# A change to a kernel

A Trainium2 kernel in raw Bass. Each change is traced through the code before it is run; then its result is given, and at the end why.

## The inputs

From the reference program:

~~~python
kernel_name = 'mk_flamingo_gated_d1_seqx_r4_28e059'
~~~

The reference program's inputs, by name, type and shape:

~~~text
x: float32 [16, 256, 512]
ctx_2048: float32 [16, 256, 512]
g_xattn: float32 [1]
g_ffn: float32 [1]
L0_xattn_time_decay: float32 [512]
L0_xattn_time_first: float32 [512]
L0_ffn_router: float32 [512, 8]
L0_ffn_w_up_gate: float32 [8, 512, 704]
L0_ffn_w_down: float32 [8, 352, 512]
L0_ffn_shared_w_up_gate: float32 [512, 2816]
L0_ffn_shared_w_down: float32 [1408, 512]
~~~

## The kernel

This version passes the check below. Parts that the changes do not touch are left out, as marked.

~~~python
from collections import namedtuple
from contextlib import ExitStack
import concourse.bass as bass
from concourse import mybir
F32, F16, U32 = mybir.dt.float32, mybir.dt.float16, mybir.dt.uint32
ALU, ACT, AX = mybir.AluOpType, mybir.ActivationFunctionType, mybir.AxisListType
P = 128
BATCH, STEPS, D = 16, 256, 512
KT = D // P
TILES = BATCH * STEPS // P
UNITS = BATCH
UT = STEPS // P
UN = UT * P
GT = 4
GROUPS = TILES // GT
NTOK = TILES * P
SEG = P + 1
E, TOPK, I, J = 8, 2, 352, 1408
CAP = -(-(NTOK * TOPK * 5) // (E * 4))
ET = CAP // P
CH = 256
EC = CAP // CH
IT = -(-I // P)
IM = [min(P, I - P * m) for m in range(IT)]
# ... lines 25 to 29 left out
WCH = 2 * KT + IT
# ... lines 31 to 33 left out
FIRST_HELD = UNITS - HELD
# ... lines 35 to 63 left out
class Unit(namedtuple("Unit", "n i")):
# ... lines 65 to 74 left out
    def fixed(self):
        return isinstance(self.n, int)
    def shift(self, d):
        return Unit(self.n, self.i + d)
    def exists(self):
        return not self.fixed or 0 <= self.v < UNITS
# ... lines 81 to 94 left out
            if o % JT == s and u.shift(-(o // JT)).exists()]
def key(u, s):
    return (u.v, s) if u.fixed else None
def build(nc, x, ctx_in, g_x, g_f, t_decay, t_first, router, w_ug, w_dn, s_ug, s_dn, out):
    es = ExitStack()
    with es:
        def sb(name, shape, dt):
            return es.enter_context(nc.sbuf_tensor(name, shape, dt))
        def pb(name, shape):
# ... lines 104 to 110 stand in the diff
        wreg = sb("wreg", [P, JT * 3 * 1024], F16)
        HW = JT * 2 * UN
        hreg = sb("hreg", [P, 3 * HW], F16)
        xT = sb("xT", [P, 2, 2, KT, UN], F16)
        srng = sb("srng", [P, 3, UN], F32)
        wkv = sb("wkv", [P, 7700], F32)
        wsp = hreg[:, 2 * HW:2 * HW + 2 * (1024 + 3 * D)].bitcast(F32)
        sU = wreg[:, 0:JT * 2048].rearrange("p (m g h k c) -> p m g h k c", m=JT, g=2, h=2, k=KT)
        sD = wreg[:, JT * 2048:JT * 3072].rearrange("p (j h c) -> p j h c", j=JT, h=2)
        hh = hreg[:, :].rearrange("p (u j h t) -> p u j h t", u=3, j=JT, h=2)
        ust = ([acc[:, (16 + 2 * m) * D:(18 + 2 * m) * D] for m in range(8)] +
               [hreg[:, HW + 2048 * r:HW + 2048 * (r + 1)].bitcast(F32) for r in range(2)] + [wsp[:, 0:1024]])
        ust = [t.rearrange("p (g k c) -> p g k c", g=2, k=KT) for t in ust]
        dst = ([acc[:, (12 + j) * D:(13 + j) * D] for j in range(4)] +
               [acc[:, (8 + j) * D:(9 + j) * D] for j in range(4)] +
               [wsp[:, 1024 + D * j:1024 + D * (j + 1)] for j in range(3)])
        at = [0]
        def carve(words):
            a = wkv[:, at[0]:at[0] + words]
            at[0] += words
            return a
        ctxb = [carve(D) for _ in range(2)]
        kbuf = carve(D)
        ek = carve(D)
        scan_in = carve(2 * KT * SEG).rearrange("p (n k s) -> p n k s", n=2, k=KT)
        scan_out = carve(2 * KT * SEG).rearrange("p (n k s) -> p n k s", n=2, k=KT)
        nd = carve(2 * D).rearrange("p (n k t) -> p n k t", n=2, k=KT)
        decay = carve(KT * SEG).rearrange("p (k s) -> p k s", k=KT)
        xln = [carve(D) for _ in range(2)]
        x16 = [carve(D).bitcast(F16) for _ in range(2)]
        assert at[0] == 7700
        UW = 2 * 2 * KT * I
        EW = UW + IT * 2 * D
        ebuf = [wkv[:, 0:EW // 2].bitcast(F16), acc[:, 0:EW // 2].bitcast(F16)]
        eU = [b[:, 0:UW].rearrange("p (g h k c) -> p g h k c", g=2, h=2, k=KT) for b in ebuf]
        eD = [b[:, UW:EW].rearrange("p (j h c) -> p j h c", j=IT, h=2) for b in ebuf]
        at[0] = EW // 2
# ... lines 148 to 154 stand in the diff
            fr[0] += words
# ... lines 156 to 162 stand in the diff
        didx = freed(E * ET).bitcast(U32)
        wslot = freed(E * ET)
        eidx = freed(4 * ET).bitcast(U32).rearrange("p (a b s) -> p a b s", a=2, b=2)
        assert fr[0] <= FIRST_HELD * UT * D
        tab_rows = srng[0:2 * KT, 1, 0:P]
        prefw = srng[:, 0, 0:2 * P].rearrange("p (m r) -> p m r", m=2)
        ident = sb("ident", [P, P], F32)
        pref = sb("pref", [P, 2, P], F16)
        iotae = sb("iotae", [P, E], F32)
# ... lines 172 to 174 left out
        rt_w = sb("rt_w", [P, 2, KT, E], F16)
# ... lines 176 to 192 left out
        ohs = sb("ohs", [P, GT, E], F16)
        ohx = sb("ohx", [P, GT + 1, E], F16)
# ... lines 195 to 200 left out
        zslot = hreg[0:E * ET // 2, 0:8 * P].bitcast(F32).rearrange("p (s n) -> p s n", n=2)
        PU = [pb(f"PU{r}", [P, 2 * UN]) for r in range(3)]
        PD = [pb(f"PD{r}", [P, 512]) for r in range(2)]
        PT = pb("PT", [P, 512])
        PR = pb("PR", [P, 512])
        PL = pb("PL", [P, 512])
        sp_waits = sem("sp_waits"); dve_waits = sem("dve_waits"); pool_waits = sem("pool_waits"); act_waits = sem("act_waits")
        tab_in = sem("tab_in"); tab_turned = sem("tab_turned")
        const_in = sem("const_in"); pmade = sem("pmade"); tabs = sem("tabs")
        exps = sem("exps"); consts = sem("consts"); rhi = sem("rhi"); rlo = sem("rlo")
        x_in = [[sem(f"x_in{p}{k}") for k in range(UT)] for p in range(2)]; v_in = [sem(f"v_in{r}") for r in range(2)]
        bn_done = [sem(f"bn{n}") for n in range(2)]; inv_done = [sem(f"inv{n}") for n in range(2)]
        k_norm = sem("k_norm"); k_turned = sem("k_turned"); v_turned = sem("v_turned"); v_used = sem("v_used")
        ek_ready = sem("ek_ready"); k2_ready = sem("k2_ready")
        d_used = sem("d_used"); scanned_d = sem("scanned_d"); summed_d = sem("summed_d"); nd_ready = sem("nd_ready")
# ... lines 216 to 222 stand in the diff
        wd_in = [sem(f"wd_in{r}") for r in range(JT)]
        wu_sc = sem("wu_sc"); wu_hi = sem("wu_hi"); wu_lo = sem("wu_lo")
        wd_sc = sem("wd_sc"); wd_hi = sem("wd_hi"); wd_lo = sem("wd_lo")
        up_ready = sem("up_ready"); silu_done = sem("silu_done"); h_ready = sem("h_ready")
        hhi_ready = sem("hhi_ready"); hlo_ready = sem("hlo_ready")
        down_ready = sem("down_ready"); down_added = sem("down_added")
        rsteps = sem("rsteps"); pos_ready = sem("pos_ready"); diff_ready = sem("diff_ready"); wexp_ready = sem("wexp_ready")
        tr_steps = sem("tr_steps")
# ... lines 231 to 238 stand in the diff
        ehhi_ready = sem("ehhi_ready"); ehlo_ready = sem("ehlo_ready")
        edown_ready = sem("edown_ready"); ostaged = sem("ostaged")
        rows_added = [sem(f"rows_added{r}") for r in range(2)]; stage_free = sem("stage_free"); moe_started = sem("moe_started")
        sums_in = sem("sums_in")
        combined = sem("combined"); out_stored = sem("out_stored")
        def acc_tile(c):
            return acc[:, bass.ds(c * D, D)]
        block = es.enter_context(nc.Block())
        x_rows, ctx_rows, out_rows = (t.rearrange("b t d -> (b t) d") for t in (x, ctx_in, out))
# ... lines 248 to 258 left out
        def _(sp):
            def wait_alone(s, v):
                sp.wait_ge(s, v)
                sp.sem_inc(sp_waits, 1)
            def load_x(u, k):
                c = u.tile(k)
                sp.dma_start(acc_tile(c), x_rows[bass.ds(c * P, P), :]).then_inc(x_in[u.par][k], 16)
            def load_ctx(c, r):
                sp.dma_start(ctxb[r], ctx_rows[bass.ds(c * P, P), :]).then_inc(v_in[r], 16)
            def load_u(m):
                for g in range(2):
                    sp.dma_start(ust[m][:, g], ug_v[:, g, m]).then_inc(wu_in[m], 16)
            def load_d(j):
                sp.dma_start(dst[j], dn_v[:, j]).then_inc(wd_in[j], 16)
            def turn_and_store(u, k):
                c = u.tile(k)
                wait_alone(xlo_ready, c + 1)
                if not (u.fixed and u.v < 2):
# ... lines 277 to 283 stand in the diff
                             acc[:, bass.ds(u.v * UT * D, UT * D)].rearrange("p (j d) -> p j d", j=UT)).then_inc(moe_started, 16)
            def unit(u, first=0):
                for s in range(first, JT):
                    if s == 1 and not (u.fixed and not 2 <= u.v < FIRST_HELD + 2):
                        start_sums(u.shift(-2))
                    for v, k in tiles_at("turn_v", u, s):
                        if v.shift(1).exists():
                            wait_alone(v_turned, v.tile(k) + 1)
                            load_ctx(v.tile(k) + 2, k)
                    for m in W_LOAD_AT.get(key(u, s), ()):
                        load_u(m)
                    for v, k in tiles_at("split_x", u, s):
                        turn_and_store(v, k)
                        if v.shift(2).exists():
                            if u.fixed and u.v in (1, 2):
                                sp.wait_ge(wd_lo, 5 if u.v == 1 and k == 0 else 6 if u.v == 1 else JT)
                                sp.wait_ge(wu_lo, JT)
# ... lines 301 to 303 left out
                    if key(u, s) == (0, 7):
                        sp.wait_ge(pmade, PMADE)
                        sp.dma_start(moe_d[NTOK - HTILES * P:NTOK + 2 * P, :].rearrange("(p a) (b c) -> p (a b) c", p=P, c=P),
# ... lines 307 to 318 left out
            with sp.Fori(*LOOP) as n:
                for i in range(2):
                    unit(Unit(n, i))
            for v in range(2 * LOOP[1], UNITS - 1):
                unit(Unit(0, v))
            def load_chunk(e, p, q):
                w = WCH * e + q
                r = (p + q) % 2
# ... lines 327 to 333 stand in the diff
                    sp.dma_start(wst[r][:, 0:I], src).then_inc(ew_in[r], 16)
                else:
# ... lines 336 to 349 stand in the diff
            sp.dma_start(sums, moe_d[held:NTOK, :].rearrange("(j p) d -> p j d", p=P)).then_inc(sums_in, 16)
            for lo in range(0, held, held // 2):
                sp.dma_start(out_rows[lo:lo + held // 2, :].rearrange("(p a) d -> p (a d)", p=P),
                             moe_d[lo:lo + held // 2, :].rearrange("(p a) d -> p (a d)", p=P)).then_inc(out_stored, 16)
            for c in range(FIRST_HELD * UT, TILES):
                sp.wait_ge(down_added, c + 1)
                sp.dma_start(out_rows[c * P:(c + 1) * P, :], acc[:, c * D:(c + 1) * D]).then_inc(out_stored, 16)
# ... lines 357 to 363 stand in the diff
            made_n = [0]
            def chain(ins):
                made_n[0] += 1
                ins.then_inc(pmade, 1)
                pool.wait_ge(pmade, made_n[0])
            chain(pool.memset(ident[:, :], 0.0))
            chain(pool.affine_select(out=ident[:, :], in_=ident[:, :], compare_op=ALU.not_equal, fill=1.0, base=0,
                                     pattern=[[-1, P]], channel_multiplier=1))
# ... lines 372 to 384 left out
            pool.iota(zslot[:, :, 0], pattern=[[1, 2 * P]], base=NTOK, channel_multiplier=0,
# ... lines 386 to 388 left out
            def wait_alone(s, v):
                pool.wait_ge(s, v)
                pool.sem_inc(pool_waits, 1)
            def inv_std(n, c):
                wait_alone(bn_done[n], 2 * c + 2)
                if not (isinstance(c, int) and c == 0):
# ... lines 395 to 401 left out
            def factors(c):
                first = isinstance(c, int) and c == 0
                if first:
# ... lines 405 to 407 left out
                if not first:
# ... lines 409 to 411 left out
                if not first:
# ... lines 413 to 422 left out
            def send_slots(r, t):
                if t == 0:
                    wait_alone(rsteps, r.end)
                for k in range(TOPK):
                    pool.indirect_dma_start(
                        out=slot_d, out_offset=bass.IndirectOffsetOnAxis(ap=sidx[:, 2 * t + k:2 * t + k + 1], axis=0),
                        in_=stw[:, k, t, :], in_offset=None).then_inc(slots_sent, 16)
            def split_up_lo(m):
                pool.wait_ge(wu_hi, m + 1)
                pool.tensor_tensor(sU[:, m, :, 1], ust[m], sU[:, m, :, 0], ALU.subtract).then_inc(wu_lo, 1)
            def split_down_lo(m):
                pool.wait_ge(wd_hi, m + 1)
                pool.tensor_tensor(sD[:, m, 1], dst[m], sD[:, m, 0], ALU.subtract).then_inc(wd_lo, 1)
            def unit(u, first=0):
                for s in range(first, JT):
# ... lines 438 to 451 left out
                    if u.par == 0 and s > 6 and not (u.fixed and (u.v < 2 or u.v == UNITS - 2)):
                        send_slots(group_route(u.half - 1), s - 7)
                    if u.fixed and u.v == UNITS - 3 and s > 8:
                        send_slots(group_route(u.half), s - 9)
                    if u.fixed and u.v == UNITS - 2 and s in (0, 2):
# ... lines 457 to 461 left out
            with pool.Fori(*LOOP) as n:
                for i in range(2):
                    unit(Unit(n, i))
            for v in range(2 * LOOP[1], UNITS - 1):
                unit(Unit(0, v))
            for r in LAST:
                for t in range(UT):
                    send_slots(r, t)
            pool.wait_ge(slots_sent, 16 * TOPK * TILES)
# ... lines 471 to 477 stand in the diff
            def take_indices(e, p):
# ... lines 479 to 491 stand in the diff
                    pool.sem_inc(stage_free, 1)
                for s in range(ET):
# ... lines 494 to 502 stand in the diff
                        in_=ostage[s % 2], in_offset=None, compute_op=ALU.add).then_inc(rows_added[s % 2], 16)
                    if s >= 1:
                        retire(s - 1)
# ... lines 506 to 512 stand in the diff
            expert(E - 2, 0)
            expert(E - 1, 1, last=True)
        @block.scalar
        def _(act):
            for n, t in enumerate((t_first, t_decay)):
                act.dma_start(tab_rows[n * KT:(n + 1) * KT, :], t.rearrange("(k c) -> k c", c=P)).then_inc(tab_in, 16)
            act.dma_start(gates[:, 0:1], g_x.partition_broadcast(P)).then_inc(const_in, 16)
            act.dma_start(gates[:, 1:2], g_f.partition_broadcast(P)).then_inc(const_in, 16)
            act.dma_start(rt_f[:, :, :], router.rearrange("(k p) e -> p k e", p=P)).then_inc(const_in, 16)
            act.wait_ge(consts, 2)
            act.activation(decay[:, :, 1], PR[:, KT:2 * KT], ACT.Exp).then_inc(exps, 1)
# ... lines 524 to 526 left out
            def wait_alone(s, v):
                act.wait_ge(s, v)
                act.sem_inc(act_waits, 1)
            def split_down_hi(m):
                act.wait_ge(wd_in[m], 16)
                act.activation(dst[m], dst[m], ACT.Copy, scale=WS).then_inc(wd_sc, 1)
                act.wait_ge(wd_sc, m + 1)
                act.activation(sD[:, m, 0], dst[m], ACT.Copy).then_inc(wd_hi, 1)
            def split_up_hi(m):
                act.wait_ge(wu_in[m], 32)
                act.activation(ust[m], ust[m], ACT.Copy, scale=WS).then_inc(wu_sc, 1)
                act.wait_ge(wu_sc, m + 1)
                act.activation(sU[:, m, :, 0], ust[m], ACT.Copy).then_inc(wu_hi, 1)
            def norm_k(c):
                if not (isinstance(c, int) and c == 0):
                    wait_alone(k_turned, c)
                wait_alone(inv_done[0], 3 * c + 3)
                act.activation(kbuf, acc_tile(c), ACT.Identity, bias=nmr[:, 0:1], scale=rstd[:, 0:1]).then_inc(k_norm, 1)
            def exp_k(c):
                act.wait_ge(k_turned, c + 1)
                if not (isinstance(c, int) and c == 0):
                    act.wait_ge(k2_ready, c)
                act.activation(ek, PT[:, :], ACT.Exp).then_inc(ek_ready, 1)
# ... lines 550 to 556 stand in the diff
                act.activation(x16[k][:, 0:D], acc_tile(c), ACT.Identity, bias=nmr[:, 1:2],
                               scale=rstd[:, 1:2]).then_inc(xhi_ready, 1)
            def gate_factors():
                act.wait_ge(const_in, 16 * 3)
                act.activation(gates[:, 2:4], gates[:, 0:2], ACT.Tanh).then_inc(exps, 1)
                act.activation(rt_w[:, 0], rt_f[:, :, :], ACT.Copy, scale=WS).then_inc(rhi, 1)
            def exp_diff(r):
                act.wait_ge(diff_ready, r.i + 1)
                act.activation(wexp[:, 1, 0:r.nt], wexp[:, 0, 0:r.nt], ACT.Exp, scale=1.0 / WS).then_inc(wexp_ready, 1)
# ... lines 566 to 573 left out
            def hidden_hi(u, m, buf):
                n = JT * u.v + m
                r = m % SP_N
                if m == 0:
                    if u.fixed and u.v == 0:
                        act.wait_ge(slots_zeroed, 16)
                    elif u.fixed and u.v == 1:
                        act.wait_ge(wu_lo, JT)
                    elif buf < 2:
# ... lines 583 to 587 left out
                act.activation(hh[:, buf, m, 0, :], srng[:, r, :], ACT.Copy).then_inc(hhi_ready, 1)
            def buf_of(u):
                return 2 if u.fixed and u.v == UNITS - 1 else u.par
            def unit(u, first=0, also=None):
                for s in range(first, JT):
# ... lines 593 to 600 left out
                    if u.fixed and u.v >= UNITS - 2:
                        if s == (6 if u.v == UNITS - 2 else 2):
                            exp_diff(LAST[u.par])
                    elif u.par == 1 and s == 7 and not (u.fixed and u.v < 0):
# ... lines 605 to 609 left out
                    if not (u.fixed and u.v < 0):
                        if s > 0:
                            hidden_hi(u, s - 1, buf_of(u))
                        elif not (u.fixed and u.v == 0):
# ... lines 614 to 620 left out
            with act.Fori(*LOOP) as n:
                for i in range(2):
                    unit(Unit(n, i))
            for v in range(2 * LOOP[1], UNITS - 1):
                unit(Unit(0, v))
            def weights_hi(e, p, q, half):
                r = (p + q) % 2
                act.wait_ge(ew_in[r], 16 * (WCH * half + (WCH * p + q) // 2 + 1))
                if q < 2 * KT:
                    act.activation(eU[p][:, q % 2, 0, q // 2], wst[r][:, 0:I], ACT.Copy, scale=WS).then_inc(ew_hi, 1)
# ... lines 631 to 645 stand in the diff
                r = (p + j + m) % 2
                M = IM[m]
                act.wait_ge(eup_ready, n + 1)
                if not (isinstance(e, int) and n < 2):
                    act.wait_ge(ehlo_ready, n - 1)
                act.activation(esr[r][0:M, :], PU[r][0:M, 0:CH], ACT.Silu, scale=1.0 / WS).then_inc(esilu_done, 1)
                act.wait_ge(eh_ready, n + 1)
                act.activation(eh[0:M, (p + j) % 2, m, 0, :], esr[r][0:M, :], ACT.Copy).then_inc(ehhi_ready, 1)
            def stage_out(e, p, j):
                cc = EC * e + j
                for t in range(2):
                    act.wait_ge(edown_ready, 2 * cc + t + 1)
                    act.wait_ge(stage_free, 2 * cc + t + 1)
                    act.activation(ostage[t], PD[t][:, :], ACT.Copy, scale=wslot[:, bass.ds(2 * cc + t, 1)]).then_inc(ostaged, 1)
            def expert(e, p, half, last=False):
                for j in range(EC):
                    for m in range(IT):
                        q = IT * j + m
                        if not last and q < WCH:
                            weights_hi(e + 1, 1 - p, q, half + p)
                        if j + 1 < EC:
# ... lines 667 to 683 stand in the diff
            expert(E - 2, 0, E // 2 - 1)
            expert(E - 1, 1, E // 2 - 1, last=True)
        @block.tensor
        def _(pe):
            def turn(dst, src):
                for kt in range(KT):
                    mm = pe.transpose(dst[:, kt * P:(kt + 1) * P], src[:, kt * P:(kt + 1) * P], ident[:, :])
                return mm
            def turn_k(u, k):
# ... lines 693 to 696 left out
                elif k == 1:
                    pe.wait_ge(ek_ready, 1)
                turn(PT, kbuf).then_inc(k_turned, 1)
            def turn_v(u, k):
# ... lines 701 to 706 left out
                turn(PR, ctxb[k]).then_inc(v_turned, 1)
            def turn_y(u, k):
                c = u.tile(k)
                pe.wait_ge(y_done, c + 1)
                if u.fixed and u.v == UNITS - 1 and k == 1:
# ... lines 712 to 714 left out
                turn(PT, nd[:, 0].rearrange("p k t -> p (k t)")).then_inc(y_turned, 1)
            def logits(u, k):
                c = u.tile(k)
                pe.wait_ge(x_turned[k], 16 * (u.v + 1))
                if isinstance(c, int) and c == 0:
# ... lines 720 to 722 left out
                if k == 1 and u.fixed and u.v == UNITS - 1:
                    pe.wait_ge(rsteps, LAST[0].base + LAST[0].pre + 1)
                elif k == 1 and u.par == 0 and not (u.fixed and u.v == 0):
                    r = group_route(u.half - 1)
                    pe.wait_ge(rsteps, r.base + r.pre + 1)
                for hl in range(2):
                    for kt in range(KT):
                        mm = pe.matmul(PL[:, 0:2 * E], xT[:, u.par, hl, kt, k * P:(k + 1) * P], rt_w[:, :, kt, :],
                                       start=(hl == 0 and kt == 0), stop=(hl == 1 and kt == KT - 1))
                mm.then_inc(logits_ready, 1)
# ... lines 733 to 737 left out
            def up_pair(u, m, attend):
# ... lines 739 to 749 left out
                for gu in range(2):
                    for kt in range(KT):
                        for a, b in ((0, 0), (0, 1), (1, 0)):
                            if done == 9:
                                attend()
                            mm = pe.matmul(PU[r][:, gu * UN:(gu + 1) * UN], sU[:, m, gu, a, kt, :], xT[:, u.par, b, kt, :],
                                           start=(kt == 0 and a + b == 0), stop=(kt == KT - 1 and a == 1))
                            done += 1
                mm.then_inc(up_ready, 1)
            def down_block(u, j):
                if u.fixed and u.v == 0:
                    pe.wait_ge(wd_lo, j + 1)
                elif j == 0:
                    pe.wait_ge(down_added, UT * u.v)
                pe.wait_ge(hlo_ready, JT * u.v + j + 1)
                for t in range(UT):
                    for a, b in ((0, 0), (0, 1), (1, 0)):
                        mm = pe.matmul(PD[t][:, :], hh[:, u.par, j, a, t * P:(t + 1) * P], sD[:, j, b, :],
                                       start=(j == 0 and a + b == 0), stop=(j == JT - 1 and a == 1))
                    if j == JT - 1:
                        mm.then_inc(down_ready, 1)
            def unit(u, first=0):
                for s in range(first, JT):
                    for v, k in tiles_at("turn_k", u, s):
                        turn_k(v, k)
                    def attend():
# ... lines 776 to 781 left out
                        if u.fixed and u.v >= UNITS - 2:
                            if s == (7 if u.v == UNITS - 2 else 2):
                                positions(LAST[u.par], TILES - 1 + u.par)
                        elif u.par == 1 and s == 7 and not (u.fixed and u.v < 0):
# ... lines 786 to 793 left out
                            down_block(u.shift(-1), s)
            pe.wait_ge(pmade, PMADE)
            pe.wait_ge(tab_in, 32)
            pe.transpose(PR[:, 0:2 * KT], tab_rows, ident[0:2 * KT, 0:2 * KT]).then_inc(tab_turned, 1)
            unit(Unit(0, -2), 1)
            for v in range(-1, 2):
                unit(Unit(0, v))
            with pe.Fori(*LOOP) as n:
                for i in range(2):
# ... lines 803 to 824 stand in the diff
                    M = IM[m]
                    if not (isinstance(e, int) and n < 2):
                        pe.wait_ge(eh_ready, n - 1)
                    else:
                        pe.wait_ge(h_ready, JT * UNITS)
                    for gu in range(2):
                        for kt in range(KT):
                            for a, b in ((0, 0), (0, 1), (1, 0)):
                                mm = pe.matmul(PU[r][0:M, gu * CH:(gu + 1) * CH], eU[p][:, gu, a, kt, m * P:m * P + M],
                                               xgT[:, (p + j) % 2, b, kt, :],
                                               start=(kt == 0 and a + b == 0), stop=(kt == KT - 1 and a == 1))
                    mm.then_inc(eup_ready, 1)
            def down_chunk(e, p, j):
                cc = EC * e + j
                pe.wait_ge(ehlo_ready, IT * (cc + 1))
                for t in range(2):
                    if j > 0:
                        pe.wait_ge(ostaged, 2 * cc)
                    for m in range(IT):
                        M = IM[m]
                        for a, b in ((0, 0), (0, 1), (1, 0)):
                            mm = pe.matmul(PD[t][:, :], eh[0:M, (p + j) % 2, m, a, t * P:(t + 1) * P],
                                           eD[p][0:M, m, b, :],
                                           start=(m == 0 and a + b == 0), stop=(m == IT - 1 and a == 1))
                    mm.then_inc(edown_ready, 1)
            def expert(e, p, last=False):
                for j in range(EC):
                    if j + 1 < EC:
# ... lines 853 to 862 stand in the diff
                if u == UNITS - 1:
                    pe.wait_ge(down_added, UT * (u - 2) + t + 1)
                buf = 2 if u == UNITS - 1 else u % 2
                pe.wait_ge(hlo_ready, JT * (u + 1))
                for j in range(JT):
                    for a, b in ((0, 0), (0, 1), (1, 0)):
                        mm = pe.matmul(PX[:, :], hh[:, buf, j, a, t * P:(t + 1) * P], sD[:, j, b, :],
                                       start=(j == 0 and a + b == 0), stop=(j == JT - 1 and a == 1))
                mm.then_inc(down_ready, 1)
            pe.wait_ge(slots_back, 16)
            pe.wait_ge(v_used, TILES)
            for n in range(2):
                pe.transpose(PR[:, n * E * ET:(n + 1) * E * ET], tokt[:, :, n],
# ... lines 876 to 891 stand in the diff
                for t in range(UT):
                    held_down(u, t)
        @block.vector
        def _(dve):
            def wait_alone(s, v):
                dve.wait_ge(s, v)
                dve.sem_inc(dve_waits, 1)
            def decay_table():
# ... lines 900 to 906 left out
            def gate_table():
# ... lines 908 to 910 left out
                dve.scalar_tensor_tensor(out=rt_w[:, 1], in0=rt_f[:, :, :], scalar=WS, in1=rt_w[:, 0],
                                         op0=ALU.mult, op1=ALU.subtract).then_inc(rlo, 1)
                dve.wait_ge(tabs, TABS)
            dve.wait_ge(tab_turned, 1)
            dve.tensor_scalar(e12[:, 1, :], PR[:, 0:KT], 0.0, None, ALU.min).then_inc(consts, 1)
            dve.tensor_scalar(e12[:, 0, :], PR[:, 0:KT], 0.0, -1.0, ALU.max, ALU.mult).then_inc(consts, 1)
            def stats(c, n):
                if not (isinstance(c, int) and c == 0):
# ... lines 919 to 925 left out
            def den(u, k):
                c = u.tile(k)
                v = PR[:, :].rearrange("p (k t) -> p k t", k=KT)
# ... lines 929 to 946 left out
            def num(u, k):
                c = u.tile(k)
                v = PR[:, :].rearrange("p (k t) -> p k t", k=KT)
# ... lines 950 to 959 left out
            def add_y(c):
                dve.wait_ge(y_turned, c + 1)
                dve.scalar_tensor_tensor(out=acc_tile(c), in0=PT[:, :], scalar=gates[:, 2:3], in1=acc_tile(c),
# ... lines 963 to 965 left out
            def split_x(u, k):
# ... lines 967 to 969 left out
                dve.tensor_tensor(x16[k][:, D:2 * D], xln[k], x16[k][:, 0:D], ALU.subtract).then_inc(xlo_ready, 1)
            def choose_experts(c):
# ... lines 972 to 978 left out
                dve.tensor_copy(topv[:, bass.ds(2 * c, 2)], top8[:, 0:2]).then_inc(top_steps, 1)
                dve.tensor_copy(topi[:, bass.ds(2 * c, 2)], top8i[:, 0:2]).then_inc(top_steps, 1)
# ... lines 981 to 986 left out
            def hidden_lo(u, m, buf):
# ... lines 988 to 990 left out
                dve.tensor_tensor(hh[:, buf, m, 1, :], srng[:, r, :], hh[:, buf, m, 0, :], ALU.subtract).then_inc(hlo_ready, 1)
# ... lines 992 to 1001 left out
            def chosen(t, r):
                return t[:, bass.ds(2 * r.c0, 2 * r.nt)].rearrange("p (t n) -> p n t", n=2)
            def route_choices(r):
                wait_alone(top_steps, 4 * (r.c0 + r.nt))
                vg, tg, nt = chosen(topv, r), chosen(topi, r), r.nt
                dve.tensor_tensor(wexp[:, 0, 0:nt], vg[:, 1], vg[:, 0], ALU.subtract).then_inc(diff_ready, 1)
# ... lines 1008 to 1027 left out
            def address_slots(r):
                nt, pre = r.nt, r.pre
                rows = rowid[:, bass.ds(r.c0, nt)]
                if not (isinstance(r.i, int) and r.i == 0):
                    wait_alone(slots_sent, 16 * TOPK * r.c0)
                for k in range(TOPK):
                    dve.tensor_copy(stw[:, k, 0:nt, 0], rows).then_inc(tr_steps, 1)
                    dve.tensor_scalar(trash[:, k, 0:nt], rows, float(TRASH + NTOK * k), None, ALU.add).then_inc(tr_steps, 1)
# ... lines 1036 to 1040 left out
                tstep(r, 8, dve.tensor_tensor(sl, sl, tr, ALU.subtract))
# ... lines 1042 to 1048 left out
            def buf_of(u):
                return 2 if u.fixed and u.v == UNITS - 1 else u.par
            def unit(u, first=0, also=None):
                for s in range(first, JT):
# ... lines 1053 to 1084 left out
                    if u.fixed and u.v >= UNITS - 2:
                        if s == (5 if u.v == UNITS - 2 else 1):
                            route_choices(LAST[u.par])
                        if s == (8 if u.v == UNITS - 2 else 2):
                            route_slots(LAST[u.par])
                    elif u.par == 1 and not (u.fixed and u.v < 0):
                        if s == 6:
                            route_choices(group_route(u.half))
                        if s == 8:
                            take_positions(group_route(u.half))
                            if u.fixed and u.v == UNITS - 3:
                                count_slots(group_route(u.half))
                                address_slots(group_route(u.half))
                    elif not (u.fixed and u.v < 2):
# ... lines 1099 to 1107 left out
            with dve.Fori(*LOOP) as n:
                for i in range(2):
                    unit(Unit(n, i))
            for v in range(2 * LOOP[1], UNITS - 1):
                unit(Unit(0, v))
            def weights_lo(e, p, q):
                w = WCH * e + q
                r = (p + q) % 2
                dve.wait_ge(ew_hi, w + 1)
                if q < 2 * KT:
                    dve.scalar_tensor_tensor(out=eU[p][:, q % 2, 1, q // 2], in0=wst[r][:, 0:I], scalar=WS,
                                             in1=eU[p][:, q % 2, 0, q // 2], op0=ALU.mult, op1=ALU.subtract).then_inc(ew_lo, 1)
                else:
# ... lines 1121 to 1133 stand in the diff
                M = IM[m]
                dve.wait_ge(esilu_done, n + 1)
                dve.scalar_tensor_tensor(out=esr[r][0:M, :], in0=PU[r][0:M, CH:2 * CH], scalar=HS / WS,
                                         in1=esr[r][0:M, :], op0=ALU.mult, op1=ALU.mult).then_inc(eh_ready, 1)
                dve.wait_ge(ehhi_ready, n + 1)
                dve.tensor_tensor(eh[0:M, (p + j) % 2, m, 1, :], esr[r][0:M, :], eh[0:M, (p + j) % 2, m, 0, :],
                                  ALU.subtract).then_inc(ehlo_ready, 1)
            def expert(e, p, last=False):
                for j in range(EC):
                    for m in range(IT):
                        q = IT * j + m
                        if not last and q < WCH:
                            weights_lo(e + 1, 1 - p, q)
                        if j + 1 < EC:
# ... lines 1148 to 1157 stand in the diff
            hidden_lo(end, JT - 2, 2)
            hidden_lo(end, JT - 1, 2)
            dve.wait_ge(slots_turned, 2)
            dve.wait_ge(moe_started, 16 * MOE_PARTS)
# ... lines 1162 to 1171 stand in the diff
            expert(E - 2, 0)
            expert(E - 1, 1, last=True)
            dve.wait_ge(sums_in, 16)
            for t in range(HTILES):
                c = FIRST_HELD * UT + t
                dve.tensor_tensor(acc_tile(c), sums[:, t], acc_tile(c), ALU.add).then_inc(combined, 1)
            dve.wait_ge(combined, HTILES)
            for c in range(FIRST_HELD * UT, TILES):
                add_down(c, c % UT, (PD, (PT, PR))[c // UT % 2])
_INS = ["x", "ctx_2048", "g_xattn", "g_ffn", "L0_xattn_time_decay", "L0_xattn_time_first", "L0_ffn_router",
        "L0_ffn_w_up_gate", "L0_ffn_w_down", "L0_ffn_shared_w_up_gate", "L0_ffn_shared_w_down"]
def kernel(**inputs):
# ... lines 1184 to 1188 left out
    for name in _INS:
        a = np.ascontiguousarray(inputs[name])
        arrays[f"in_{name}"] = a
        args.append(nc.dram_tensor(f"in_{name}", a.shape, mybir.dt.from_np(a.dtype), kind="ExternalInput").ap())
    args.append(nc.dram_tensor("out_0", (BATCH, STEPS, D), F32, kind="ExternalOutput").ap())
    build(nc, *args)
    return run(nc, [arrays], core_ids=[0]).results[0]["out_0"]
~~~

## The check

Each version is built for the chip and then run in the instruction-level simulator with its race detector on. The run must end, and the outputs must be finite and agree with the reference within bounds. A version can fail by a data race, a semaphore race, a deadlock, NaN or inf, wrong values, a read of memory that it has not written, or a refusal by the build. The simulator fills memory that was never written with NaN and refuses most reads of bytes that still belong to an earlier tile. The race detector takes semaphore waits and drains, with what follows from them, as order. Queue order serves between TensorE's matmuls and transposes, except in the row-tile case below; on another engine it does not order a compute instruction's write after an earlier compute instruction's read, whatever the distance. It also counts as data races, when nothing orders them, two engines on one PSUM bank and 32-partition quadrant, reads included; two matmuls from different row tiles of one tiling mode into one bank and quadrant; and two Pool instructions in which different Q7 cores both read or both write the same 16 partitions, the cores being counted from each operand's start partition. A wait on an engine's compute instruction covers its earlier compute instructions. Most reads of SBUF or PSUM bytes last written under another tensor's name are refused, padding included.

## Change 1, to the kernel above

~~~diff
--- before.py
+++ after.py
@@ -104,7 +104,7 @@
             return es.enter_context(nc.psum_tensor(name, shape, F32))
         def sem(name):
             return es.enter_context(nc.semaphore(name))
-        xln_d = nc.dram_tensor("xln_d", (NTOK, D), F32, kind="Internal").ap()
+        xhl_d = nc.dram_tensor("xhl_d", (NTOK, 2 * D), F16, kind="Internal").ap()
         moe_d = nc.dram_tensor("moe_d", (NTOK + 2 * P, D), F32, kind="Internal").ap()
         slot_d = nc.dram_tensor("slot_d", (TRASH + TOPK * NTOK, 2), F32, kind="Internal").ap()
         acc = sb("acc", [P, TILES * D], F32)
@@ -148,7 +148,7 @@
         wst = [carve(D) for _ in range(2)]
         tokt = wkv[0:E * ET, at[0]:at[0] + 2 * P].rearrange("p (s n) -> p s n", n=2)
         eh = carve(2 * IT * CH).bitcast(F16).rearrange("p (r j h t) -> p r j h t", r=2, j=IT, h=2)
-        xg1 = carve(D)
+        xg2 = carve(D).bitcast(F16)
         fr = [EW // 2]
         def freed(words):
             a = acc[:, fr[0]:fr[0] + words]
@@ -156,7 +156,8 @@
             return a
         ostage = [freed(D) for _ in range(2)]
         xgT = freed(2 * KT * CH * 2 // 2).bitcast(F16).rearrange("p (r h k t) -> p r h k t", r=2, h=2, k=KT)
-        xg = [xg1, freed(D)]
+        xg = [xT[:, 0].rearrange("p h k t -> p (h k t)")[:, 2 * D * r:2 * D * (r + 1)] for r in range(2)]
+        xg += [xg2, freed(D).bitcast(F16)]
         esr = [freed(CH) for _ in range(2)]
         sums = freed(HTILES * D).rearrange("p (j c) -> p j c", j=HTILES)
         gidx = freed(E * ET).bitcast(U32)
@@ -216,7 +217,7 @@
         carried = sem("carried"); scanned = sem("scanned"); summed = sem("summed")
         rcp_done = sem("rcp_done"); y_done = sem("y_done"); y_turned = sem("y_turned"); x2_done = sem("x2_done")
         xln_ready = sem("xln_ready"); xhi_ready = sem("xhi_ready"); xlo_ready = sem("xlo_ready")
-        xln_stored = [sem(f"xln_stored{r}") for r in range(2)]
+        xhl_stored = [sem(f"xhl_stored{r}") for r in range(2)]
         x_turned = [sem(f"x_turned{r}") for r in range(2)]
         logits_ready = sem("logits_ready"); logits_taken = sem("logits_taken"); top_steps = sem("top_steps")
         wu_in = [sem(f"wu_in{r}") for r in range(JT)]
@@ -231,8 +232,13 @@
         slots_zeroed = sem("slots_zeroed"); zeros_made = sem("zeros_made"); slots_sent = sem("slots_sent")
         slots_back = sem("slots_back"); slots_turned = sem("slots_turned"); gidx_ready = sem("gidx_ready")
         eidx_ready = sem("eidx_ready")
-        gathered = [sem(f"gathered{r}") for r in range(2)]
-        xg_turned = sem("xg_turned"); xg_hi = sem("xg_hi"); xg_lo = sem("xg_lo")
+        gathered = [sem(f"gathered{r}") for r in range(4)]
+        xg_turned = [[sem(f"xg_turned{r}{t}") for t in range(2)] for r in range(2)]
+        def pair_of(e, p):
+            return e // 2 if isinstance(e, int) else (e - p) // 2
+        def turn_done(e, p, j, t):
+            q = EC * p + j
+            return xg_turned[q % 2][t], 16 * (EC * pair_of(e, p) + q // 2 + 1)
         ew_in = [sem(f"ew_in{r}") for r in range(2)]
         ew_hi = sem("ew_hi"); ew_lo = sem("ew_lo")
         eup_ready = sem("eup_ready"); esilu_done = sem("esilu_done"); eh_ready = sem("eh_ready")
@@ -277,7 +283,7 @@
                     wait_alone(up_ready, JT * (u.v - 1))
                 sp.dma_start_transpose(
                     xT[:, u.par, :, :, k * P:(k + 1) * P].rearrange("p h k t -> p (h k) t"), x16[k]).then_inc(x_turned[k], 16)
-                sp.dma_start(xln_d[bass.ds(c * P, P), :], xln[k]).then_inc(xln_stored[k], 16)
+                sp.dma_start(xhl_d[bass.ds(c * P, P), :], x16[k]).then_inc(xhl_stored[k], 16)
             def start_sums(u):
                 wait_alone(down_added, UT * u.v + UT)
                 sp.dma_start(moe_d[bass.ds(u.v * UN, UN), :].rearrange("(j p) d -> p j d", p=P),
@@ -327,7 +333,7 @@
                 if isinstance(e, int) and w < 2:
                     sp.wait_ge(xlo_ready, TILES)
                 else:
-                    sp.wait_ge(ew_lo, w - 1)
+                    wait_alone(ew_lo, w - 1)
                 if q < 2 * KT:
                     k, g = q // 2, q % 2
                     src = w_ug[bass.ds(e, 1), k * P:(k + 1) * P, g * I:(g + 1) * I].rearrange("e k c -> (e k) c")
@@ -336,14 +342,33 @@
                     j = q - 2 * KT
                     src = w_dn[bass.ds(e, 1), j * P:j * P + IM[j], :].rearrange("e k c -> (e k) c")
                     sp.dma_start(wst[r][0:IM[j], :], src).then_inc(ew_in[r], 16)
+            def turn_slots(e, p, j):
+                cc = EC * e + j
+                for t in range(2):
+                    r = (2 * (EC * p + j) + t) % 4
+                    wait_alone(gathered[r], 16 * (EC * pair_of(e, p) + (2 * (EC * p + j) + t) // 4 + 1))
+                    if not (isinstance(e, int) and cc < 2):
+                        wait_alone(eup_ready, IT * (cc - 1))
+                    sp.dma_start_transpose(
+                        xgT[:, (p + j) % 2, :, :, t * P:(t + 1) * P].rearrange("p h k t -> p (h k) t"), xg[r]).then_inc(turn_done(e, p, j, t)[0], 16)
+            def expert(e, p, last=False):
+                for j in range(EC):
+                    if j + 2 < EC:
+                        turn_slots(e, p, j + 2)
+                    elif not last:
+                        turn_slots(e + 1, 1 - p, j + 2 - EC)
+                    for q in range(IT * j, min(IT * (j + 1), WCH)):
+                        if not last:
+                            load_chunk(e + 1, 1 - p, q)
             for q in range(WCH):
                 load_chunk(0, 0, q)
-            for q in range(WCH):
-                load_chunk(1, 1, q)
-            with sp.Fori(1, E // 2) as i:
-                for p in range(2):
-                    for q in range(WCH):
-                        load_chunk(2 * i + p, p, q)
+            turn_slots(0, 0, 0)
+            turn_slots(0, 0, 1)
+            with sp.Fori(0, E // 2 - 1) as i:
+                expert(2 * i, 0)
+                expert(2 * i + 1, 1)
+            expert(E - 2, 0)
+            expert(E - 1, 1, last=True)
             for r in range(2):
                 sp.wait_ge(rows_added[r], 16 * E * ET // 2)
             held = FIRST_HELD * UN
@@ -357,7 +382,7 @@
             sp.wait_ge(out_stored, 16 * (2 + HTILES))
             sp.wait_ge(moe_started, 16 * MOE_PARTS)
             for r in range(2):
-                sp.wait_ge(xln_stored[r], 16 * UNITS)
+                sp.wait_ge(xhl_stored[r], 16 * UNITS)
             sp.wait_ge(slots_sent, 16 * TOPK * TILES)
         @block.gpsimd
         def _(pool):
@@ -471,7 +496,7 @@
             pool.dma_start(tokt, slot_d[0:E * CAP, :].rearrange("(a b) o -> a b o", b=P)).then_inc(slots_back, 16)
             pool.wait_ge(gidx_ready, 3)
             for r in range(2):
-                pool.wait_ge(xln_stored[r], 16 * UNITS)
+                pool.wait_ge(xhl_stored[r], 16 * UNITS)
                 pool.wait_ge(x_turned[r], 16 * UNITS)
             pool.wait_ge(moe_started, 16 * MOE_PARTS)
             pool.sem_inc(stage_free, 2)
@@ -479,13 +504,14 @@
                 pool.tensor_copy(eidx[:, p, 0, :], gidx[:, bass.ds(ET * e, ET)]).then_inc(eidx_ready, 1)
                 pool.tensor_copy(eidx[:, p, 1, :], didx[:, bass.ds(ET * e, ET)]).then_inc(eidx_ready, 1)
                 wait_alone(eidx_ready, 2 * e + 2)
-            AHEAD = 6
-            def gather_rows(e, p, s, first):
-                if not first:
-                    wait_alone(xg_turned, ET * e + s - 1)
+            AHEAD = 8
+            def gather_rows(e, p, s):
+                if not (isinstance(e, int) and ET * e + s < 4):
+                    wait_alone(*turn_done(e, p, (s - 4) // 2, s % 2))
+                r = (ET * p + s) % 4
                 pool.indirect_dma_start(
-                    out=xg[s % 2], out_offset=None, in_=xln_d,
-                    in_offset=bass.IndirectOffsetOnAxis(ap=eidx[:, p, 0, s:s + 1], axis=0)).then_inc(gathered[s % 2], 16)
+                    out=xg[r], out_offset=None, in_=xhl_d,
+                    in_offset=bass.IndirectOffsetOnAxis(ap=eidx[:, p, 0, s:s + 1], axis=0)).then_inc(gathered[r], 16)
             def expert(e, p, last=False):
                 def retire(s):
                     wait_alone(rows_added[s % 2], 16 * (ET // 2 * e + s // 2 + 1))
@@ -494,9 +520,9 @@
                     if s == ET - AHEAD and not last:
                         take_indices(e + 1, 1 - p)
                     if s + AHEAD < ET:
-                        gather_rows(e, p, s + AHEAD, False)
+                        gather_rows(e, p, s + AHEAD)
                     elif not last:
-                        gather_rows(e + 1, 1 - p, s + AHEAD - ET, False)
+                        gather_rows(e + 1, 1 - p, s + AHEAD - ET)
                     wait_alone(ostaged, ET * e + s + 1)
                     pool.indirect_dma_start(
                         out=moe_d, out_offset=bass.IndirectOffsetOnAxis(ap=eidx[:, p, 1, s:s + 1], axis=0),
@@ -506,7 +532,7 @@
                 retire(ET - 1)
             take_indices(0, 0)
             for s in range(AHEAD):
-                gather_rows(0, 0, s, s < 2)
+                gather_rows(0, 0, s)
             with pool.Fori(0, E // 2 - 1) as i:
                 expert(2 * i, 0)
                 expert(2 * i + 1, 1)
@@ -550,7 +576,8 @@
             def norm_x2(u, k):
                 c = u.tile(k)
                 if not (u.fixed and u.v == 0):
-                    wait_alone(xln_stored[k], 16 * u.v)
+                    wait_alone(xlo_ready, c - 1)
+                    wait_alone(xhl_stored[k], 16 * u.v)
                     wait_alone(x_turned[k], 16 * u.v)
                 wait_alone(inv_done[1], 3 * c + 3)
                 act.activation(xln[k], acc_tile(c), ACT.Identity, bias=nmr[:, 1:2], scale=rstd[:, 1:2]).then_inc(xln_ready, 1)
@@ -631,15 +658,6 @@
                 else:
                     j = q - 2 * KT
                     act.activation(eD[p][0:IM[j], j, 0], wst[r][0:IM[j], :], ACT.Copy, scale=WS).then_inc(ew_hi, 1)
-            def gather_hi(e, p, j):
-                cc = EC * e + j
-                for t in range(2):
-                    act.wait_ge(xg_turned, 2 * cc + t + 1)
-                    if not (isinstance(e, int) and cc < 2):
-                        act.wait_ge(eup_ready, IT * (cc - 1))
-                    T = (PT, PR)[t]
-                    act.activation(xgT[:, (p + j) % 2, 0, :, t * P:(t + 1) * P],
-                                   T[:, :].rearrange("p (k t) -> p k t", k=KT), ACT.Copy).then_inc(xg_hi, 1)
             def expert_hidden(e, p, j, m):
                 cc = EC * e + j
                 n = IT * cc + m
@@ -667,17 +685,11 @@
                             expert_hidden(e, p, j + 1, m)
                         elif not last:
                             expert_hidden(e + 1, 1 - p, 0, m)
-                    if j + 2 < EC:
-                        gather_hi(e, p, j + 2)
-                    elif not last:
-                        gather_hi(e + 1, 1 - p, j + 2 - EC)
                     stage_out(e, p, j)
             unit(Unit(0, UNITS - 1), 0, lambda q: weights_hi(0, 0, q, 0))
             hidden_hi(Unit(0, UNITS - 1), JT - 1, 2)
-            gather_hi(0, 0, 0)
             for m in range(IT):
                 expert_hidden(0, 0, 0, m)
-            gather_hi(0, 0, 1)
             with act.Fori(0, E // 2 - 1) as i:
                 expert(2 * i, 0, i)
                 expert(2 * i + 1, 1, i)
@@ -803,22 +815,12 @@
                     unit(Unit(n, i))
             for v in range(2 * LOOP[1], UNITS):
                 unit(Unit(0, v))
-            def turn_slots(e, p, j):
-                cc = EC * e + j
-                for t in range(2):
-                    s = 2 * j + t
-                    pe.wait_ge(gathered[t], 16 * cc + 16)
-                    if not isinstance(e, int) or cc > 0:
-                        pe.wait_ge(xg_lo, 2 * cc)
-                    T = (PT, PR)[t]
-                    for kt in range(KT):
-                        mm = pe.transpose(T[:, kt * P:(kt + 1) * P], xg[s % 2][:, kt * P:(kt + 1) * P], ident[:, :])
-                    mm.then_inc(xg_turned, 1)
             def up_chunk(e, p, j):
                 cc = EC * e + j
                 if j == 0:
                     pe.wait_ge(ew_lo, WCH * (e + 1))
-                pe.wait_ge(xg_lo, 2 * cc + 2)
+                for t in range(2):
+                    pe.wait_ge(*turn_done(e, p, j, t))
                 for m in range(IT):
                     n = IT * cc + m
                     r = (p + j + m) % 2
@@ -853,10 +855,6 @@
                         up_chunk(e, p, j + 1)
                     elif not last:
                         up_chunk(e + 1, 1 - p, 0)
-                    if j + 2 < EC:
-                        turn_slots(e, p, j + 2)
-                    elif not last:
-                        turn_slots(e + 1, 1 - p, j + 2 - EC)
                     down_chunk(e, p, j)
             def held_down(u, t):
                 PX = (PD, (PT, PR))[u % 2][t]
@@ -876,16 +874,13 @@
                              ident[0:E * ET, 0:E * ET]).then_inc(slots_turned, 1)
             pe.wait_ge(x2_done, TILES)
             pe.wait_ge(gidx_ready, 3)
-            turn_slots(0, 0, 0)
             pe.wait_ge(down_added, FIRST_HELD * UT)
             up_chunk(0, 0, 0)
-            turn_slots(0, 0, 1)
             with pe.Fori(0, E // 2 - 1) as i:
                 expert(2 * i, 0)
                 expert(2 * i + 1, 1)
             expert(E - 2, 0)
             expert(E - 1, 1, last=True)
-            pe.wait_ge(xg_lo, ET * E)
             for u in range(FIRST_HELD, UNITS):
                 if u % 2 == 0:
                     pe.wait_ge(ostaged, ET * E)
@@ -1121,13 +1116,6 @@
                     j = q - 2 * KT
                     dve.scalar_tensor_tensor(out=eD[p][0:IM[j], j, 1], in0=wst[r][0:IM[j], :], scalar=WS,
                                              in1=eD[p][0:IM[j], j, 0], op0=ALU.mult, op1=ALU.subtract).then_inc(ew_lo, 1)
-            def gather_lo(e, p, j):
-                for t in range(2):
-                    dve.wait_ge(xg_hi, 2 * (EC * e + j) + t + 1)
-                    T = (PT, PR)[t]
-                    dve.tensor_tensor(xgT[:, (p + j) % 2, 1, :, t * P:(t + 1) * P],
-                                      T[:, :].rearrange("p (k t) -> p k t", k=KT),
-                                      xgT[:, (p + j) % 2, 0, :, t * P:(t + 1) * P], ALU.subtract).then_inc(xg_lo, 1)
             def expert_hidden(e, p, j, m):
                 n = IT * (EC * e + j) + m
                 r = (p + j + m) % 2
@@ -1148,10 +1136,6 @@
                             expert_hidden(e, p, j + 1, m)
                         elif not last:
                             expert_hidden(e + 1, 1 - p, 0, m)
-                    if j + 2 < EC:
-                        gather_lo(e, p, j + 2)
-                    elif not last:
-                        gather_lo(e + 1, 1 - p, j + 2 - EC)
             unit(Unit(0, UNITS - 1), 0, lambda q: weights_lo(0, 0, q))
             end = Unit(0, UNITS - 1)
             hidden(end, JT - 1)
@@ -1162,10 +1146,8 @@
             dve.tensor_scalar(gidx[:, :], PR[:, 0:E * ET], float(NTOK - 1), None, ALU.min).then_inc(gidx_ready, 1)
             dve.tensor_copy(didx[:, :], PR[:, 0:E * ET]).then_inc(gidx_ready, 1)
             dve.tensor_scalar(wslot[:, :], PR[:, E * ET:2 * E * ET], gates[:, 0:1], None, ALU.mult).then_inc(gidx_ready, 1)
-            gather_lo(0, 0, 0)
             for m in range(IT):
                 expert_hidden(0, 0, 0, m)
-            gather_lo(0, 0, 1)
             with dve.Fori(0, E // 2 - 1) as i:
                 expert(2 * i, 0)
                 expert(2 * i + 1, 1)
~~~

### Trace

1. The diff, in order.
- DRAM `xln_d` (F32, D wide) becomes `xhl_d` (F16, 2D wide).
- `xg1` becomes `xg2`, a F16 view of the same words. `xg` becomes four slots: two in `xT[:, 0]`, then `xg2`, then one in `acc`.
- `xln_stored` becomes `xhl_stored`; `gathered` grows to 4; `xg_turned` becomes 2x2; `xg_hi` and `xg_lo` go; `pair_of` and `turn_done` are new.
- SP stores `x16[k]`, turns slots by DMA, and interleaves weight loads.
- Pool gathers 8 ahead.
- ACT gains a wait in `norm_x2`. ACT and DVE lose `gather_hi` and `gather_lo`. PE loses its turns through PT and PR, and a final `xg_lo` wait.

2. Constants. NTOK=4096, CAP=1280, ET=10, EC=5, IT=3, KT=4, JT=11, WCH=11, UNITS=16. Each expert has 10 slots and 5 chunks; each pair has 20 slots and 10 chunks.

3. Sizes and places. `xT[:, 0]` holds 2*4*256=2048 halves, so two slots of 1024 fit. In `wkv`, EW//2=4352; `wst` reaches 5376, `eh` 6912 and `xg2` 7424, under 7700. In `acc` the freed words are unchanged. Transpose output `"p h k t -> p (h k) t"` is 8 blocks of 128, and its source is 1024 halves of 2 bytes into SBUF from SP. The Trainium skill's DMA page asks for HWDGE, 2-byte data, 32-byte alignment and partitions in multiples of 16. The slot offsets are multiples of 512 words or lie at word 6912, so the relative alignment holds. Semaphores grow by three.

4. Does the gathered row hold the right data? `x16[k]` holds hi in 0:D and lo = `xln - hi` in D:2D. The turned blocks land as h=0 then h=1, which `xgT[..., b, kt, :]` expects. Neither gather casts (F16 to F16). The store follows `wait_alone(xlo_ready, c + 1)`, so both halves exist. Values match the old path.

5. Could ACT overwrite `xln[k]` while DVE reads it, now that `xln[k]` itself is no longer stored? For tile c the last user is tile c-2. `wait_alone(xlo_ready, c - 1)` covers tiles 0..c-2. At c=2 it asks for 1, which is tile 0. `x16[k]` is read by two DMAs, waited through `xhl_stored[k]` and `x_turned[k]` at 16*u. Both readers are held.

6. First gathers into reused bytes. `xg[0:2]` lie in `xT[:, 0]`, last read by PE for unit 14. Pool waits `gidx_ready` 3, behind DVE's `slots_turned`, which PE raises after its unit loop. DMA writers of xT are waited by `x_turned` 16*UNITS. `xg2` overlaps x16 (words 6676 to 7700): `xhl_stored` and `x_turned` are waited. The acc slot is behind `moe_started`. `eh` overlaps xln and x16, but ACT writes it only after `eup_ready`, hence after a turn, a gather and those Pool waits. The same chain orders the first writes of `xgT` and `esr`.

7. Gather counts. SP waits `16 * (5*pair + (2*(5p+j)+t)//4 + 1)` on `gathered[r]`. Pair 0, slot 0: r=0, 16. Slot 4: r=0, 32. Slot 19: r=3, 80. Pair 1, slot 0: 96. Five gathers per semaphore per pair, so they agree. Pool's r=`(ET*p+s)%4` matches.

8. Turn counts. Before gathering s, Pool waits the turn of s-4. For p=0, s=0 of pair 1, j=-2 gives q=-2: parity 0 and 16*(5-1+1)=80. The previous pair's q=8 gives 16*(0+4+1)=80 with parity 0. s=2 gives q=-1: parity 1 and 80, equal to q=9. p=1, s=0 gives q=3, slot 6, and r=10%4=2=6%4. Final expert s=9: q=5+2=7, slot 15, r=19%4=3. All negative indices resolve correctly. Whether the symbolic `//` builds is not decided by printed lines.

9. Can two DMAs be open on one of these semaphores, the hazard the skill's DMA page describes? Turn of chunk cc waits `eup_ready` 3*(cc-1), so chunk cc-2 was multiplied, and PE had waited for its turn. That also frees `xgT[(p+j)%2]`. Gather s+4 follows turn s, which waited gather s. Pool's wait on chunk j+2 precedes the gather of slot 2j+8 that chunk j+4 needs, so a later increment cannot overtake it. No shared count.

10. Indices. `take_indices(e+1)` now happens at s=2. It overwrites the p-set of expert e-1, whose scatters retired at the end of e-1 and whose last gather finished before its `ostaged`. Slots 8 and 9 of e are gathered at s=0 and 1 from the current set.

11. Deadlock? SP iteration j turns j+2 (needs up j and gathers from Pool step 2j-4), then loads q=3j..3j+2. Load 3j+2 needs `ew_lo` of 3j, done by DVE before its hidden block at j+1. PE's up j+1 needs turn j+1 from the previous SP iteration. Start: Pool's gather of slot 4 waits turn of slot 0, reached after SP's eleven loads for expert 0, whose splits lie in unit 15. SP then turns chunk 2 after `eup_ready` 3, and ACT's prologue hidden blocks supply `eh_ready`. At j=3 SP loads 9 and 10; at j=4 none; PE needs all eleven only at j=4. At the end, Pool's gather at step 1 needs turn 7, within SP's reach. The cycle does not close.

12. Waits lost with the blocks. Did `xg_lo` protect PD at j==0, where `down_chunk` has no `ostaged` wait? PE first runs `up_chunk(e,1)`; its m=2 waits `eh_ready` n-1, the m=0 hidden block of that chunk. DVE made that after ACT's Silu, which ACT issues after `stage_out(e-1,4)`. PD is therefore read out before it is written. PU keeps `eh_ready`. `wslot` reaches ACT through PE's `gidx_ready` wait and `edown_ready`. eD of the other parity is rewritten after that same stage_out.

13. PT and PR at `held_down`: no expert code uses them now. PR's last reader is DVE's index work, covered by `gidx_ready` 3; PT's is `add_y`, covered by `x2_done` TILES. PE passed both, so the removed wait guards nothing left.

14. Forecast. The riskiest new access is the gather into `xT[:, 0]` and `xg2`, closed by the `gidx_ready`, `xhl_stored` and `x_turned` waits. The remaining doubt is the symbolic floor division in `pair_of` and unprinted lines. No fault was found, so a pass is expected.

Verdict before the run: it passes the check (chance of passing: 84 in 100).

### Result

The version passed the check. It also gave the right result on a Trainium2 chip.

## Why change 1 passed

A near version failed with a semaphore race:

~~~text
SemaphoreRace: Pool (I-1766) waits for semaphore $201 xg_turned0 >= 16, which can be met by SP (I-466) (incremented it to 16) and also by SP (I-472) (incremented it to 32): on hardware the wait may pass after either.
~~~

From that version to this one:

~~~diff
--- before.py
+++ after.py
@@ -234,5 +234,10 @@
         eidx_ready = sem("eidx_ready")
         gathered = [sem(f"gathered{r}") for r in range(4)]
-        xg_turned = [sem(f"xg_turned{r}") for r in range(2)]
+        xg_turned = [[sem(f"xg_turned{r}{t}") for t in range(2)] for r in range(2)]
+        def pair_of(e, p):
+            return e // 2 if isinstance(e, int) else (e - p) // 2
+        def turn_done(e, p, j, t):
+            q = EC * p + j
+            return xg_turned[q % 2][t], 16 * (EC * pair_of(e, p) + q // 2 + 1)
         ew_in = [sem(f"ew_in{r}") for r in range(2)]
         ew_hi = sem("ew_hi"); ew_lo = sem("ew_lo")
@@ -342,9 +347,9 @@
                 for t in range(2):
                     r = (2 * (EC * p + j) + t) % 4
-                    wait_alone(gathered[r], 16 * (EC * (e - p) // 2 + (2 * (EC * p + j) + t) // 4 + 1))
+                    wait_alone(gathered[r], 16 * (EC * pair_of(e, p) + (2 * (EC * p + j) + t) // 4 + 1))
                     if not (isinstance(e, int) and cc < 2):
                         wait_alone(eup_ready, IT * (cc - 1))
                     sp.dma_start_transpose(
-                        xgT[:, (p + j) % 2, :, :, t * P:(t + 1) * P].rearrange("p h k t -> p (h k) t"), xg[r]).then_inc(xg_turned[t], 16)
+                        xgT[:, (p + j) % 2, :, :, t * P:(t + 1) * P].rearrange("p h k t -> p (h k) t"), xg[r]).then_inc(turn_done(e, p, j, t)[0], 16)
             def expert(e, p, last=False):
                 for j in range(EC):
@@ -503,5 +508,5 @@
             def gather_rows(e, p, s):
                 if not (isinstance(e, int) and ET * e + s < 4):
-                    wait_alone(xg_turned[s % 2], 16 * (EC * e + (s - 4) // 2 + 1))
+                    wait_alone(*turn_done(e, p, (s - 4) // 2, s % 2))
                 r = (ET * p + s) % 4
                 pool.indirect_dma_start(
@@ -816,5 +821,5 @@
                     pe.wait_ge(ew_lo, WCH * (e + 1))
                 for t in range(2):
-                    pe.wait_ge(xg_turned[t], 16 * (cc + 1))
+                    pe.wait_ge(*turn_done(e, p, j, t))
                 for m in range(IT):
                     n = IT * cc + m
~~~

The weakest place is the completion count of the slot transposes. At the start SP issues `turn_slots(0, 0, 0)` and `turn_slots(0, 0, 1)`. Their gathers, slots 0 to 3, wait for no turn, and `eup_ready` is waited only from chunk 2. Nothing therefore makes chunk 0's transposes land before chunk 1's are issued.

In the near version both chunks raised `xg_turned[t]`. Pool's wait for 16 could be met by SP (I-466), reaching 16, or SP (I-472), reaching 32. These are likely the turns of chunks 0 and 1 at t=0. The DMA page of the Trainium skill states the rule: two DMAs in flight must not share one semaphore on which a wait counts only the earlier one, since the later one's partial increments can fill the earlier one's count. The message enforces it.

Here `return xg_turned[q % 2][t], ...` gives neighbouring chunks different semaphores. The next user of the same one is chunk cc+2. SP first waits `eup_ready` at 3*(cc+1), which PE reaches only after it waited chunk cc's turn and multiplied it. So each semaphore has one transpose open. A pair has ten chunks, five per parity, hence the step of 80 in `EC * pair_of(e, p)`; the negative `q` at an expert's start also lands right: q=-2 in pair 1 gives parity 0 and 80, as q=8 in pair 0.

The trace in hindsight. The forecast was right. Step 9 decided it, with step 8's counts; it tested for two open DMAs per semaphore, though it never named the opening chunks 0 and 1.

Step 3 is false in "The slot offsets are multiples of 512 words or lie at word 6912": the `acc` slot starts at word 4352+1024+2048=7424, which is 14.5*512; it is still 32-byte aligned relative to `acc`.

Step 11 is false in "ACT's prologue hidden blocks supply `eh_ready`": DVE increments `eh_ready`; ACT increments `esilu_done`.

Steps 8 and 14 left the symbolic `//` open; the build settles it. Step 14's unprinted lines caused no failure.

To carry over. When a copy path moves to DMAs issued ahead, list for each completion semaphore the first two issues and find the wait that makes the first land before the second is issued; where none exists and a wait counts only the first, they need such a wait or separate semaphores.
